# A change to a kernel

A Trainium2 kernel in raw Bass. Each change is traced through the code before it is run; then its result is given, and at the end why.

## The inputs

From the reference program:

~~~python
kernel_name = 'mk_seq_preln_d1_jaxref_r8_34bab7'
~~~

The reference program's inputs, by name, type and shape:

~~~text
L0_attn_x: float32 [2, 2048, 128]
L0_attn_in_W: float32 [128, 128]
L0_attn_in_b: float32 [128]
L0_attn_log_dt: float32 [128]
L0_attn_C: float32 [128, 32, 2]
L0_attn_log_A_real: float32 [128, 32]
L0_attn_A_imag: float32 [128, 32]
L0_attn_D_skip: float32 [128]
L0_attn_glu_W: float32 [256, 128]
L0_attn_glu_b: float32 [256]
L0_attn_out_W: float32 [128, 128]
L0_attn_out_b: float32 [128]
L0_ffn_router_w: float32 [128, 14]
L0_ffn_rms_w: float32 [14, 128]
L0_ffn_w1: float32 [14, 128, 256]
L0_ffn_w2: float32 [14, 256, 128]
L0_ffn_rms_w_s: float32 [2, 128]
L0_ffn_w1_s: float32 [2, 128, 256]
L0_ffn_w2_s: float32 [2, 256, 128]
~~~

## The kernel

This version passes the check below. Parts that the changes do not touch are left out, as marked.

~~~python
from contextlib import ExitStack
import numpy as np
import concourse.bass as bass
from concourse import mybir
F32 = mybir.dt.float32
U32 = mybir.dt.uint32
ALU = mybir.AluOpType
ACT = mybir.ActivationFunctionType
AX = mybir.AxisListType
P = 128
LN_EPS = 1e-5
RMS_EPS = 1.1920929e-07
PI = float(np.pi)
MAGIC = 12582912.0
LOG2E = float(np.log2(np.e))
LN2_HI = 0.693359375
LN2_LO = float(np.log(2.0) - 0.693359375)
TWO_PI = 6.2831850
FACT = [1.0, 1.0, 2.0, 6.0, 24.0, 120.0, 720.0, 5040.0, 40320.0, 362880.0]
def build_kernel(nc, x, in_w, in_b, log_dt, c_par, log_a, a_imag, d_skip, glu_w, glu_b,
                 out_w, out_b, router_w, rms_w, w1, w2, rms_ws, w1s, w2s, out):
    B, L, D = x.shape
    N = a_imag.shape[1]
    NT = B * L // P
    NC = L // P
    NPAIR = D // 2
    NG, HG = 4, D // 4
    PG = HG // 2
    NX = D // 4
    E, ES, HID = w1.shape[0], w1s.shape[0], w1.shape[2]
    EA, HC = E + ES, HID // P
    TOKENS = B * L
    ROUTES = 2 * TOKENS
    STEP = 6
    NBLK = -(-(ROUTES // P + E - 1) // STEP) * STEP
    UNROLL = 2 * STEP
    LOOPS = (NBLK - STEP) // UNROLL
    LOADS = NBLK - STEP + UNROLL
    RB = TOKENS // P + 1
    NULL = E * RB
    NROW = (NULL + 1) * P
    ROW = D + 2
    NOWHERE = 1 << 20
# ... lines 44 to 55 stand in the diff
        def sb(name, shape, dt=F32):
            return ctx.enter_context(nc.sbuf_tensor(name, shape, dt))
        def sem(name):
            return ctx.enter_context(nc.semaphore(name))
        bank = [ctx.enter_context(nc.psum_tensor(f"bank{i}", [P, 512], F32)) for i in range(8)]
        x_sb = sb("x_sb", [P, NT, D])
        xn = sb("xn", [P, NT, D])
        xnT = sb("xnT", [P, 2, 512])
        u = sb("u", [P, D, NT])
        v1 = sb("v1", [P, D, 2, N])
        v2 = sb("v2", [P, NPAIR, P])
        area = sb("area", [P, 13312])
        v2_flat = v2[:].rearrange("p q s -> p (q s)")
        xn_flat = xn[:].rearrange("p i d -> p (i d)")
        abb = [a_.rearrange("p (h c) -> p h c", h=HG) for a_ in
               (area[:, 0:2048], area[:, 2048:4096], xn_flat[:, 0:2048], xn_flat[:, 2048:4096])]
        mag = area[:, 4096:8192].rearrange("p (g m) -> p g m", g=NG)
        trig = [t_.rearrange("p (r m) -> p r m", r=2) for t_ in
                (area[:, 8192:10240], area[:, 10240:12288], area[:, 0:2048], area[:, 2048:4096])]
        rnd = area[:, 12288:13312]
        s_bd = sb("s_bd", [P, NPAIR, 2, NT])
        st = sb("st", [P, 2, NX, NT])
        v1_flat = v1[:].rearrange("p h r n -> p (h r n)")
        hank = [h_.rearrange("p (h t) -> p h t", h=HG)
                for h_ in (area[:, 8192:12288], xn_flat, area[:, 0:4096], area[:, 4096:8192])]
        yq = area[:, 0:4096]
# ... lines 82 to 87 left out
        sg = v2_flat[:, 6144:7168].rearrange("p (z m) -> p z m", z=2)
        ga = v2_flat[:, 7168:8192].rearrange("p (z m) -> p z m", z=2)
        hx = area[:, 0:NT * 2 * ROW].rearrange("p (i k c) -> p i k c", i=NT, k=2)
        u_flat = u[:].rearrange("p h c -> p (h c)")
        lg, lgm, gt = [u_flat[:, 64 * i:64 * i + TILES * E].rearrange("p (i e) -> p i e", e=E) for i in range(3)]
        oh, sel = [u_flat[:, 192 + 128 * i:192 + 128 * i + 2 * TILES * E].rearrange("p (k i e) -> p k i e", k=2, e=E)
                   for i in range(2)]
        seen, upto, first = [u_flat[:, 448 + 128 * i:448 + 128 * i + (TILES + 1) * E].rearrange("p (e i) -> p e i", e=E)
                             for i in range(3)]
        best = u_flat[:, 896:896 + 8 * TILES].rearrange("p (i n) -> p i n", i=TILES)
        which = u_flat[:, 960:960 + 8 * TILES].bitcast(U32).rearrange("p (i n) -> p i n", i=TILES)
        x2T = u_flat[:, 2048:3072].rearrange("p (z m) -> p z m", z=2)
        w2h = u_flat[:, 3584:4096].rearrange("p (e d) -> p e d", e=ES * HC)
        ended = u_flat[:, 1024:1024 + E]
        cols = u_flat[:, 1056:1058]
# ... lines 103 to 109 stand in the diff
        yl = area[:, 0:8192].rearrange("p (k i d) -> p k i d", k=2, i=NT)
        ident = sb("ident", [P, P])
        exch = sb("exch", [P, P])
        srow = sb("srow", [P, 1])
        halfpi = sb("halfpi", [P, 1])
        zero = sb("zero", [P, 1])
        spare = sb("spare", [P, 1])
        inb_bc = sb("inb_bc", [P, D])
        outb_bc = sb("outb_bc", [P, D])
        glub = sb("glub", [P, 2])
        dskip = sb("dskip", [P, NG])
        wnat = v2[:, NPAIR - 4:NPAIR, :]
        wT = sb("wT", [P, 4, P])
        p33 = sb("p33", [P, N + 1])
        z33 = sb("z33", [P, N + 1])
# ... lines 125 to 149 left out
        stats = sb("stats", [P, NT, 6])
        mv = sb("mv", [P, NT, 2])
        ve = sb("ve", [P, NT])
        wsum = sb("wsum", [P, 1])
        rstdr = sb("rstdr", [P, NT])
        shift = sb("shift", [P, CH, 4])
        glubh = sb("glubh", [P, 1])
        rs0 = sb("rs0", [P, NT])
        rs1 = sb("rs1", [P, NT])
        rstd = sb("rstd", [P, NT])
        nmr = sb("nmr", [P, NT])
        rs2 = sb("rs2", [P, NT])
        rs1p = sb("rs1p", [P, NT])
        cbig_flat = cbig[:].rearrange("p q m -> p (q m)")
        upper, ones = cbig_flat[:, 0:P], cbig_flat[:, P:2 * P]
        iota_e, region = cbig_flat[:, 256:256 + E], cbig_flat[:, 272:272 + E]
        xinit = sb("xinit", [P, ROW])
# ... lines 167 to 173 stand in the diff
        gsum = sb("gsum", [P, TILES])
        e14 = [sb(f"e14_{i}", [P, E]) for i in range(4)]
        pos = area[:, 12824:12888].bitcast(U32).rearrange("p (k i) -> p k i", k=2)
        etab = sb("etab", [P, NBLK + STEP], U32)
# ... lines 178 to 185 stand in the diff
        kp_dram = nc.dram_tensor("kp_dram", [NG * P, 256], F32, kind="Internal")
        par_in = sem("par_in")
        x_in = [sem(f"x_in{g}") for g in range(4)]
        w_in = sem("w_in")
        b_in = sem("b_in")
        const_ready = sem("const_ready")
        pool_step = sem("pool_step")
        dve_step = sem("dve_step")
        act_step = sem("act_step")
        ab_ready = sem("ab_ready")
        ab_out = sem("ab_out")
        abb_in = [sem(f"abb_in{g}") for g in range(NG)]
        abb_used = sem("abb_used")
        turns_ready = sem("turns_ready")
        psin_ready = sem("psin_ready")
# ... lines 201 to 260 left out
        ids_ready = sem("ids_ready")
# ... lines 262 to 284 left out
        so_ps = sem("so_ps")
        so_added = sem("so_added")
        rows_out = sem("rows_out")
        xs_in = [sem(f"xs_in{z}") for z in range(UNROLL)]
# ... lines 289 to 296 left out
        yb_out = [sem(f"yb_out{z}") for z in range(STEP)]
        low_in = [sem(f"low_in{c}") for c in range(CH // 2)]
# ... lines 299 to 301 left out
        def in_bank(u_):
            if WOVEN <= u_ < SH_FIRST:
# ... lines 304 to 323 left out
        def _(sp):
# ... lines 325 to 328 left out
            def load_x(g):
                sp.dma_start(x_sb[:, 8 * g:8 * g + 8, :], x_tok[:, 8 * g:8 * g + 8, :]).then_inc(x_in[g], 16)
# ... lines 331 to 364 left out
            for e in range(0, SP_PADS, 4):
                _, ends = nc.values_load_multi_w_load_instructions(
                    ptab[0:1, e:min(e + 4, SP_PADS)], engines=[mybir.EngineType.SP], min_val=0, max_val=(NULL - 1) * P)
                for r in ends:
                    sp.dma_start(xs_dram.ap()[bass.ds(r, P), :], xinit[:]).then_inc(pads_out, 16)
            sp.wait_ge(btab_ready, 1)
            sp.wait_ge(pads_out, 16 * (E + 1))
            xs_rows = xs_dram.ap().rearrange("(b p) c -> p b c", p=P)
            def load_rows(first, z0, routed=None, n=4):
                _, places = nc.values_load_multi_w_load_instructions(
                    btab[0:1, bass.ds(first, n)], engines=[mybir.EngineType.SP], min_val=0, max_val=NULL)
                if routed is not None:
                    sp.wait_ge(rows_out, routed)
                for z, r in enumerate(places, z0):
                    sp.dma_start(xs[:, z, :], xs_rows[:, bass.ds(r, 1), :]
                                 .rearrange("p b c -> p (b c)")).then_inc(xs_in[z], 16)
            for z in range(0, UNROLL, 4):
# ... lines 382 to 388 stand in the diff
            with sp.Fori(0, LOOPS - 1) as it:
                for z in range(0, UNROLL, 4):
                    sp.wait_ge(yb_ready, it * UNROLL + (z + 4 + 2))
                    load_rows(it * UNROLL + (UNROLL + z), z)
            sp.wait_ge(yb_ready, (LOOPS - 1) * UNROLL + 4 + 2)
            load_rows(LOOPS * UNROLL, 0)
            sp.wait_ge(yb_ready, (LOOPS - 1) * UNROLL + 6 + 2)
            load_rows(LOOPS * UNROLL + 4, 4, n=2)
            for z in range(STEP, STEP + 4):
                sp.wait_ge(xs_in[z], 16 * LOOPS)
                sp.nop().then_inc(xs_in[z], 16)
            for z, r in enumerate(low):
                sp.wait_ge(yb_out[z], r)
            for c in range(CH // 2):
                rows = slice(8 * c, 8 * c + 8)
                sp.dma_start(yl[:, 0, rows], y_tok[:, 0, rows]).then_inc(low_in[c], 16)
            for z, r in enumerate(high):
                sp.wait_ge(yb_out[z], r)
            for c in range(CH):
                rows = slice(4 * c, 4 * c + 4)
                sp.dma_start(yl[:, 1, rows], y_tok[:, 1, rows]).then_inc(high_in[c], 16)
            out_tok = out.rearrange("b (c p) d -> p (b c) d", p=P)
            for c in range(CH):
                rows = slice(4 * c, 4 * c + 4)
                sp.wait_ge(sum_ready, c + 1)
                sp.dma_start(out_tok[:, rows], x_sb[:, rows]).then_inc(out_done, 16)
# ... lines 415 to 421 stand in the diff
            g_ = nc.gpsimd
            steps = [0]
            def link(ins):
                steps[0] += 1
                ins.then_inc(pool_step, 1)
                pool.wait_ge(pool_step, steps[0])
            link(g_.memset(ident[:], 0.0))
            link(g_.affine_select(out=ident[:], in_=ident[:], compare_op=ALU.not_equal, fill=1.0,
                                  base=0, pattern=[[-1, P]], channel_multiplier=1))
            link(g_.memset(exch[:], 0.0))
            link(g_.affine_select(out=exch[:], in_=exch[:], compare_op=ALU.not_equal, fill=1.0,
                                  base=-(P - 1), pattern=[[1, P]], channel_multiplier=1))
            link(g_.iota(srow[:], pattern=[[0, 1]], base=0, channel_multiplier=1,
                         allow_small_or_imprecise_dtypes=True))
            g_.memset(halfpi[:], PI / 2)
            link(g_.memset(zero[:], 0.0))
            g_.memset(dskip[:], 0.0).then_inc(dskip_zero, 1)
            link(g_.memset(xinit[:], 0.0))
            g_.memset(xinit[:, D:D + 1].bitcast(U32), NOWHERE).then_inc(xinit_ready, 1)
            link(g_.memset(cbig[:], 0.0))
            g_.engine_nop().then_inc(const_ready, 1)
            tt, ts = g_.tensor_tensor, g_.tensor_scalar
# ... lines 444 to 490 left out
            g_.engine_nop().then_inc(q_ready, 1)
            pool.wait_ge(u_ps, 8)
            g_.memset(ksb, 0.0).then_inc(ksb_zero, 1)
            pool.wait_ge(k_ps, NG)
            link(g_.memset(ones, 1.0))
            link(g_.affine_select(out=upper, in_=ones, compare_op=ALU.is_gt, fill=0.0,
                                  base=0, pattern=[[1, P]], channel_multiplier=-1))
            g_.iota(iota_e, pattern=[[1, E]], base=0, channel_multiplier=0, allow_small_or_imprecise_dtypes=True)
            g_.iota(region, pattern=[[RB * P, E]], base=0, channel_multiplier=0,
                    allow_small_or_imprecise_dtypes=True).then_inc(iota_ready, 1)
            pool.wait_ge(y_ps, 1)
            pool.wait_ge(b_in, 48)
            pool.wait_ge(x0_ready, 2)
            for g in range(4):
                rows = slice(8 * g, 8 * g + 8)
                g_.tensor_tensor(x_sb[:, rows], x_sb[:, rows], outb_bc[:].unsqueeze(1).broadcast_to([P, 8, D]),
# ... lines 507 to 513 stand in the diff
            g_.memset(first[:, :, 0:1], 0.0).then_inc(iota_ready, 1)
            pool.wait_ge(ids_ready, 1)
            for c in range(CH):
                pool.wait_ge(hx_ready, c + 1)
                pool.wait_ge(pos_ready, c + 1)
                for i in range(TILES * c, TILES * c + TILES):
                    for k in range(2):
                        pool.indirect_dma_start(out=xs_dram.ap(), out_offset=bass.IndirectOffsetOnAxis(ap=pos[:, k, i:i + 1], axis=0),
                                                in_=hx[:, i, k, :], in_offset=None, bounds_check=NROW - 1,
                                                oob_is_err=False).then_inc(rows_out, 16)
            last_row = pool.to_reg(ROUTES - 1)
# ... lines 525 to 531 stand in the diff
            with pool.Fori(0, LOOPS) as it:
# ... lines 533 to 539 stand in the diff
            steps = [0]
            def link(ins):
                steps[0] += 1
                ins.then_inc(dve_step, 1)
                dve.wait_ge(dve_step, steps[0])
            v.memset(s_bd[:], 0.0).then_inc(sbd_zero, 1)
            dve.wait_ge(w_in, 48)
            link(v.tensor_reduce(out=wsum[:], in_=wnat[:, 0, :], axis=AX.X, op=ALU.add))
            link(v.tensor_scalar(wsum[:], wsum[:], 1.0 / D, None, ALU.mult))
            v.tensor_scalar(wnat[:, 0, :], wnat[:, 0, :], wsum[:, 0:1], None, ALU.subtract).then_inc(centred, 1)
            dve.wait_ge(par_in, 64)
            link(v.tensor_scalar(p33[:], p33[:], -87.0, 88.0, ALU.max, ALU.min))
            link(v.tensor_scalar(z33[:], p33[:], LOG2E, MAGIC + 127.0, ALU.mult, ALU.add))
            link(v.tensor_scalar(q33[:], z33[:], -(MAGIC + 127.0), None, ALU.add))
            link(v.scalar_tensor_tensor(out=r33[:], in0=q33[:], scalar=-LN2_HI, in1=p33[:], op0=ALU.mult, op1=ALU.add))
            link(v.scalar_tensor_tensor(out=r33[:], in0=q33[:], scalar=-LN2_LO, in1=r33[:], op0=ALU.mult, op1=ALU.add))
# ... lines 556 to 559 left out
            link(v.tensor_scalar(z33[:].bitcast(U32), z33[:].bitcast(U32), 23, None, ALU.logical_shift_left))
# ... lines 561 to 565 left out
            link(v.tensor_scalar(fr[:, 1, :], ab[:, 1, :], float(P), None, ALU.mult))
            link(v.tensor_scalar(frq[:], fr[:], MAGIC, None, ALU.add))
            link(v.tensor_scalar(frq[:], frq[:], -MAGIC, None, ALU.add))
            link(v.tensor_tensor(fr[:], fr[:], frq[:], ALU.subtract))
            v.tensor_scalar(frq[:].bitcast(U32), fr[:].bitcast(U32), 0x7FFFFFFF, None, ALU.bitwise_and).then_inc(turns_ready, 1)
# ... lines 571 to 574 left out
            def ln_stats(g):
                dve.wait_ge(x_in[g], 16)
                for i in range(8 * g, 8 * g + 8):
                    last = v.bn_stats(stats[:, i, :], x_sb[:, i, :])
                link(last)
            def ln_scale():
# ... lines 581 to 586 left out
                link(v.scalar_tensor_tensor(out=y1, in0=y2, scalar=1.0 / D, in1=y1, op0=ALU.mult, op1=ALU.add))
                link(v.tensor_scalar(ve[:], y1, LN_EPS, None, ALU.add))
                link(v.tensor_scalar(y0.bitcast(U32), ve[:].bitcast(U32), -0.5, RSQRT_SEED, ALU.mult, ALU.add))
# ... lines 590 to 600 left out
            def reversed_roots():
                dve.wait_ge(rev_ps, 1)
                link(v.tensor_copy(rstdr[:], bank[0][:, 0:NT]))
            def table_args(g):
# ... lines 605 to 610 left out
                link(v.tensor_scalar(rv, f, srow[:, 0:1], MAGIC, ALU.mult, ALU.add))
                link(v.tensor_scalar(rnd, rnd, -MAGIC, None, ALU.add))
# ... lines 613 to 615 left out
                v.tensor_scalar(trig[g][:, 0].bitcast(U32), trig[g][:, 1].bitcast(U32), 0x7FFFFFFF, None,
# ... lines 617 to 656 left out
            def weigh_states(g):
                dve.wait_ge(b_ps, g + 1)
                x_ = slice(8 * g, 8 * g + 8)
                shape = [P, 2, 8, NT]
# ... lines 661 to 688 left out
            for i in range(25, NT):
                last = v.tensor_scalar(x_sb[:, i, :], x_sb[:, i, :], rs1p[:, i:i + 1], nmr[:, i:i + 1], ALU.mult, ALU.add)
# ... lines 691 to 701 left out
            def over_experts(a):
                return a.unsqueeze(2).broadcast_to([P, TILES, E])
            after, nb, cnb, wgt = [x_[:] for x_ in e14]
# ... lines 705 to 709 left out
            def chunk_step(c, r, unit):
                norm, routes = c < CH, 0 <= r < CH
                if norm:
                    k = slice(TILES * c, TILES * c + TILES)
                    src, y0, tmp, root = vars2[:, c], root0[:, c], roott[:, c], roots[:, c]
                if routes:
                    kr = slice(TILES * r, TILES * r + TILES)
                    dve.wait_ge(r_ps, r + 1)
                    v.tensor_tensor(lg, bank[1][:, 0:TILES * E].rearrange("p (i e) -> p i e", e=E),
                                    over_experts(roots[:, r, 1]), ALU.mult)
                    v.drain()
                    for i in range(TILES):
                        v.max(best[:, i, :], lg[:, i, :])
                if norm:
                    dve.wait_ge(o_ps, c + 1)
                    v.tensor_tensor(x_sb[:, k], bank[4][:].rearrange("p (i d) -> p i d", i=TILES), x_sb[:, k],
                                    ALU.add).then_inc(x2_ready, 1)
                v.drain()
                if routes:
# ... lines 729 to 732 left out
                    for i in range(TILES):
                        v.max_index(which[:, i, :], best[:, i, :], lg[:, i, :])
                if norm:
                    for i in range(TILES * c, TILES * c + TILES):
                        v.bn_stats(stats[:, i, :], x_sb[:, i, :])
# ... lines 738 to 740 left out
                if routes:
                    chosen = which[:, :, 0:2].rearrange("p i k -> p k i").unsqueeze(3).broadcast_to([P, 2, TILES, E])
                    v.tensor_tensor(oh, iota_e.unsqueeze(1).unsqueeze(1).broadcast_to([P, 2, TILES, E]), chosen, ALU.is_equal)
                if norm:
                    for i in range(TILES * c, TILES * c + TILES):
                        v.bn_aggr(mv[:, i, :], stats[:, i, :])
                v.drain()
                if routes:
                    v.tensor_tensor(seen[:, :, 1:TILES + 1].rearrange("p e i -> p i e"), oh[:, 0], oh[:, 1], ALU.add)
                if norm:
                    v.tensor_scalar(vars2[:, c, 1], mv[:, k, 1], LN_EPS, None, ALU.add)
                    v.tensor_scalar(vars2[:, c, 0], mv[:, k, 1], 1.0 + RMS_EPS, RMS_EPS * LN_EPS, ALU.mult, ALU.add)
                v.drain()
                if routes:
                    v.tensor_tensor_scan(upto.rearrange("p e i -> p (e i)"), first.rearrange("p e i -> p (e i)"),
                                         seen.rearrange("p e i -> p (e i)"), 0.0, ALU.mult, ALU.add)
                if norm:
                    v.tensor_scalar(y0.bitcast(U32), src.bitcast(U32), -0.5, RSQRT_SEED, ALU.mult, ALU.add)
# ... lines 759 to 765 stand in the diff
                    v.scalar_tensor_tensor(out=tmp, in0=src, scalar=-0.703952253, in1=y0, op0=ALU.mult, op1=ALU.mult)
                    v.drain()
                    v.tensor_tensor(tmp, tmp, y0, ALU.mult)
                    v.drain()
                    v.scalar_tensor_tensor(out=y0, in0=tmp, scalar=1.68191391, in1=y0, op0=ALU.add, op1=ALU.mult)
                if routes:
                    if not norm:
# ... lines 773 to 782 stand in the diff
                if r == CH - 1:
                    dve.wait_ge(count_ps, 1)
                    v.tensor_copy(after, bank[1][:, 0:E])
                v.drain()
                if r == CH - 1:
                    v.tensor_copy(ptab[0:1], after[0:1]).then_inc(ptab_ready, 1)
                if routes:
                    with nc.allow_low_precision(reason="the sums are whole numbers"):
                        v.tensor_reduce(pos[:, :, kr], sel, AX.X, ALU.add)
                    dve.wait_ge(ex_ready, r + 1)
                    v.tensor_reduce(total[:], gt, AX.X, ALU.add)
                if norm:
                    v.tensor_tensor(tmp, src, y0, ALU.mult)
                v.drain()
                if routes:
# ... lines 798 to 806 left out
                if routes:
                    v.reciprocal(hx[:, kr, 0, D + 1], gsum[:])
# ... lines 809 to 811 left out
                if routes:
                    v.tensor_tensor(hx[:, kr, 1, D + 1], hx[:, kr, 0, D + 1], e2[:], ALU.mult).then_inc(pos_ready, 1)
# ... lines 814 to 818 left out
            def add_looped(u_):
                dve.wait_ge(so_ps, u_ + 1)
                row = x_sb[:, bass.ds(u_, 1), :].rearrange("p i d -> p (i d)")
                v.tensor_tensor(row, bank[7][:, P:P + D], row, ALU.add).then_inc(so_added, 1)
            def add_group(u_, n):
                dve.wait_ge(so_ps, u_ + n)
                v.tensor_tensor(x_sb[:, u_:u_ + n], bank[out_bank(u_)][:, out_at(u_):out_at(u_) + P * n]
                                .rearrange("p (i d) -> p i d", i=n), x_sb[:, u_:u_ + n], ALU.add).then_inc(so_added, n)
            dve.wait_ge(rwm_ps, 1)
            v.scalar_tensor_tensor(out=rw[:], in0=bank[1][:, 0:E], scalar=-1.0 / D, in1=rw[:],
# ... lines 829 to 832 left out
            for i in range(CH + 1):
# ... lines 834 to 836 left out
                if 3 <= i < CH:
                    add_group(i - 3, 1)
# ... lines 839 to 843 left out
            v.tensor_scalar(nb, nb, MAGIC, None, ALU.add)
            v.drain()
            v.tensor_scalar(nb, nb, -MAGIC, None, ALU.add)
            v.drain()
            v.tensor_tensor_scan(cnb, ones[:, 0:E], nb, 0.0, ALU.mult, ALU.add)
            v.tensor_scalar(wgt, nb, -1.0, float(RB), ALU.mult, ALU.add)
            v.drain()
            v.tensor_scalar(wgt[:, E - 1:E], nb[:, E - 1:E], 0.0, float(2 * NULL), ALU.mult, ALU.add)
            v.tensor_scalar(ended, cnb, srow[:, 0:1], None, ALU.is_le)
            v.drain()
            v.tensor_reduce(cols[:, 0:1], ended[:, 0:E - 1], AX.X, ALU.add)
            v.tensor_tensor(nb, ended, wgt, ALU.mult)
            v.drain()
            v.tensor_reduce(cols[:, 1:2], nb, AX.X, ALU.add)
            v.drain()
            v.tensor_tensor(cols[:, 1:2], cols[:, 1:2], srow[:], ALU.add).then_inc(cols_ready, 1)
            dve.wait_ge(rows_ps, 1)
# ... lines 861 to 873 stand in the diff
            v.engine_nop().then_inc(yb_ready, 2)
            def fetch_weights(at, z):
                r = dve.value_load(etab[0:1, bass.ds(at, 1)], min_val=0, max_val=(E - 1) * HID)
                v.tensor_copy(wc[:, z % STEP], v1_flat.rearrange("p (w m) -> p w m", w=2)[:, :, bass.ds(r, HID)]).then_inc(wc_ready, 1)
            dve.wait_ge(w1_ready, CH)
            dve.wait_ge(ew2_in, 16 * 2 * HC)
            fetch_weights(0, 0)
            fetch_weights(1, 1)
            add_group(WOVEN - 3, 3)
# ... lines 883 to 913 stand in the diff
        def _(act):
            a = nc.scalar
            steps = [0]
            def link(ins):
                steps[0] += 1
                ins.then_inc(act_step, 1)
                act.wait_ge(act_step, steps[0])
            act.dma_start(wnat[:, 0, :], in_w).then_inc(w_in, 16)
            act.dma_start(wnat[:, 1:3, :], glu_w.rearrange("(c p) h -> p c h", p=P)).then_inc(w_in, 16)
            act.dma_start(wnat[:, 3, :], out_w).then_inc(w_in, 16)
            act.dma_start(inb_bc[:], in_b.partition_broadcast(P)).then_inc(b_in, 16)
            act.dma_start(outb_bc[:], out_b.partition_broadcast(P)).then_inc(b_in, 16)
            act.dma_start(glub[:], glu_b.rearrange("(c p) -> p c", p=P), allow_slow_non_contiguous=True).then_inc(b_in, 16)
            act.dma_start(rmsn[0:E, :], rms_w).then_inc(rms_in, 16)
            act.dma_start(rmsn[E:EA, :], rms_ws).then_inc(rms_in, 16)
# ... lines 929 to 950 left out
            a.activation(mag128[:], ab[:, 0, :], ACT.Exp, scale=float(P))
# ... lines 952 to 971 left out
            def add_norm(lo, hi):
                for i in range(lo, hi):
                    last = a.activation(x_sb[:, i, :], x_sb[:, i, :], ACT.Identity, bias=nmr[:, i:i + 1],
# ... lines 975 to 1036 left out
            def normalise(c):
                act.wait_ge(scale_ready, c + 1)
                k = slice(4 * c, 4 * c + 4)
                for i in range(4):
                    last = a.activation(hx[:, 4 * c + i, 0, 0:D], x_sb[:, 4 * c + i, :], ACT.Identity,
# ... lines 1042 to 1044 left out
                a.copy(hx[:, k, 1, 0:D], hx[:, k, 0, 0:D]).then_inc(hx_ready, 1)
# ... lines 1046 to 1053 left out
            def tanh_shared(u_):
                act.wait_ge(sh_ps, u_ + 1)
                if u_ >= 3:
                    act.wait_ge(so_ps, u_ - 2)
# ... lines 1058 to 1095 left out
            def silu_shared(u_, z):
                act.wait_ge(sh_ps, u_ + 1)
                a.activation(ysh[:, z % 2].rearrange("p e m -> p (e m)"), bank[6][:], ACT.Silu).then_inc(sh_ready, 1)
# ... lines 1099 to 1101 left out
            for u_ in range(WOVEN, SH_FIRST):
                act.wait_ge(sh_ps, u_ + 1)
                act.wait_ge(so_ps, u_ - 2)
                a.activation(half[u_ % 3].rearrange("p e m -> p (e m)"), bank[in_bank(u_)][:], ACT.Silu).then_inc(sh_ready, 1)
                e = SP_PADS + u_ - WOVEN
                if e < E:
                    if e == SP_PADS:
                        act.wait_ge(ptab_ready, 1)
                    r = act.value_load(ptab[0:1, e:e + 1], min_val=0, max_val=(NULL - 1) * P)
                    act.dma_start(xs_dram.ap()[bass.ds(r, P), :], xinit[:]).then_inc(pads_out, 16)
            a.nop().then_inc(xt_ready, 2)
            a.nop().then_inc(act_ready, 2)
            def copy_xsT(q, p):
                act.wait_ge(xt_ps, q + 1)
                act.wait_ge(hid_ps, q + 1)
                a.copy(xsT[:, p % 3], bank[p % 2][:, 0:2 * P]).then_inc(xt_ready, 1)
            def silu(q, p):
                act.wait_ge(hid_ps, q + 4)
                act.wait_ge(yb_ps, q + 1)
                a.activation(act_sb[:, p % 3], bank[2 + p % 2][:], ACT.Silu).then_inc(act_ready, 1)
            copy_xsT(0, 0)
            copy_xsT(1, 1)
            silu(0, 0)
# ... lines 1125 to 1137 stand in the diff
            pe.wait_ge(const_ready, 1)
            pe.wait_ge(w_in, 48)
            pe.wait_ge(centred, 1)
            for c in range(4):
                last = tr(bank[4][:, P * c:P * c + P], wnat[:, c, :], ident[:])
            last.then_inc(wT_ps, 1)
            def turn_x(i):
                if i % 2 == 0:
                    pe.wait_ge(x_in[i // 2], 16)
                if i >= 2:
                    pe.wait_ge(xnT_ready, i - 1)
                for c in range(4):
                    last = mm(bank[i % 2][:, P * c:P * c + P], x_sb[:, 4 * i + c, :], exch[:], start=True, stop=True)
                last.then_inc(xnT_ps, 1)
            def project_in(i):
# ... lines 1153 to 1195 left out
            for i in range(8):
                if i < 7:
                    turn_x(i + 1)
                if i == 6:
                    pe.wait_ge(xnT_ready, 7)
                    pe.wait_ge(scaled, 1)
                    mm(bank[0][:, 0:NT], exch[:], rstd[:], start=True, stop=True).then_inc(rev_ps, 1)
# ... lines 1203 to 1277 left out
            def turn_h0(c):
# ... lines 1279 to 1282 left out
                for q in range(4):
                    last = tr(bank[0][:, P * q:P * q + P], hx[:, 4 * c + q, 0, 0:D], ident[:])
                last.then_inc(hT_ps, 1)
            def turn_x2(c):
# ... lines 1287 to 1289 left out
                if c >= 4:
                    pe.wait_ge(so_added, c - 3)
                for q in range(4):
                    last = tr(bank[5][:, P * q:P * q + P], x_sb[:, 4 * c + q, :], ident[:])
                last.then_inc(x2T_ps, 1)
            def route(c):
# ... lines 1296 to 1299 left out
                for i in range(TILES):
                    last = mm(bank[1][:, E * i:E * i + E], x2T[:, c % 2, P * i:P * i + P], rw[:], start=True, stop=True)
                last.then_inc(r_ps, 1)
            def count_routes(c):
# ... lines 1304 to 1306 left out
                here = bank[7][:, 0:TILES * E]
                mm(here, upper, seen[:, :, 1:TILES + 1].rearrange("p e i -> p i e"), start=True, stop=False)
                mm(here, ones, upto[:, :, 0:TILES].rearrange("p e i -> p i e"), start=False, stop=True).then_inc(rank_ps, 1)
# ... lines 1310 to 1330 left out
            def shared_out(u_):
                if u_ < WOVEN:
                    pe.wait_ge(gated, u_ + 1)
                    pe.wait_ge(x2T_ready, min(u_ + 4, CH))
                    if u_ == WOVEN - 3:
                        pe.wait_ge(so_added, u_)
# ... lines 1337 to 1342 left out
                elif u_ == WOVEN + 8:
                    pe.wait_ge(so_added, WOVEN)
                for e in range(ES * HC):
                    last = mm(bank[out_bank(u_)][:, out_at(u_):out_at(u_) + D], half[u_ % 3][:, e, :],
                              w2h[:, e, :] if u_ < WOVEN else w2_sb[:, E + e // HC, e % HC, :],
                              start=(e == 0), stop=(e == ES * HC - 1))
                last.then_inc(so_ps, 1)
# ... lines 1350 to 1352 left out
            for i in range(CH + 1):
# ... lines 1354 to 1369 left out
                if i == CH:
                    mm(bank[1][:, 0:E], ones, upto[:, :, TILES], start=True, stop=True).then_inc(count_ps, 1)
# ... lines 1372 to 1392 left out
            for u_ in range(WOVEN + 1, SH_FIRST):
                shared_out(u_)
                if u_ + 3 < SH_FIRST:
                    shared_in(u_ + 3)
            pe.wait_ge(sh_ready, SH_FIRST)
            pe.wait_ge(x2_ready, CH)
            def shared_in_loop(u_):
                pe.wait_ge(sh_ready, u_)
                for e in range(ES * HC):
                    last = mm(bank[6][:, P * e:P * e + P], w1_sb[:, E + e // HC, P * (e % HC):P * (e % HC) + P],
                              h0T[:, bass.ds(u_ * P, P)], start=True, stop=True)
                last.then_inc(sh_ps, 1)
            def shared_out_loop(u_, z):
                pe.wait_ge(sh_ready, u_ + 1)
                for e in range(ES * HC):
                    last = mm(bank[7][:, P:P + D], ysh[:, z % 2, e, :],
                              w2_sb[:, E + e // HC, e % HC, :], start=(e == 0), stop=(e == ES * HC - 1))
# ... lines 1410 to 1416 stand in the diff
                pe.wait_ge(xt_ready, q + 1)
                for j in range(2):
                    last = tr(bank[p % 2][:, P * j:P * j + P], xs[:, (2 * p + j) % UNROLL, 0:D], ident[:])
                last.then_inc(xt_ps, 1)
            def first_matrix(q, p):
                pe.wait_ge(xt_ready, q + 3)
                pe.wait_ge(wc_ready, q * 2 + 2)
                pe.wait_ge(act_ready, q + 1)
                for j in range(2):
                    for c in range(HC):
                        last = mm(bank[2 + p % 2][:, HID * j + P * c:HID * j + P * c + P],
                                  wc[:, (2 * p + j) % STEP, 1, P * c:P * c + P], xsT[:, p % 3, P * j:P * j + P],
                                  start=True, stop=True)
                last.then_inc(hid_ps, 1)
            def second_matrix(q, p, kept=None):
                pe.wait_ge(act_ready, q + 3)
                if kept is not None:
                    pe.wait_ge(yb_ready, kept)
                for j in range(2):
                    for c in range(HC):
                        last = mm(bank[4 + p % 2][:, D * j:D * j + D], act_sb[:, p % 3, HID * j + P * c:HID * j + P * c + P],
                                  wc[:, (2 * p + j) % STEP, 0, P * c:P * c + P], start=(c == 0), stop=(c == HC - 1))
# ... lines 1439 to 1449 stand in the diff
                    turn_rows(it * (UNROLL // 2) + (g + 2), it * 16 + 16 * (1 + 2 * (g + 2) // UNROLL), g + 2)
# ... lines 1451 to 1460 stand in the diff
def kernel(**inputs):
    import concourse.bacc as bacc
    from concourse.bass_utils import run_bass_kernel_spmd
    nc = bacc.Bacc("TRN2", target_bir_lowering=False, num_devices=1)
    arrays, args = {}, []
    for name in _INS:
        a = np.ascontiguousarray(inputs[name])
        arrays[f"in_{name}"] = a
        args.append(nc.dram_tensor(f"in_{name}", a.shape, mybir.dt.from_np(a.dtype), kind="ExternalInput").ap())
    out = nc.dram_tensor("out_x", (2, 2048, 128), F32, kind="ExternalOutput").ap()
    build_kernel(nc, *args, out)
    r = run_bass_kernel_spmd(nc, [arrays], core_ids=[0])
    return r.results[0]["out_x"]
~~~

## The check

Each version is built for the chip and then run in the instruction-level simulator with its race detector on. The run must end, and the outputs must be finite and agree with the reference within bounds. A version can fail by a data race, a semaphore race, a deadlock, NaN or inf, wrong values, a read of memory that it has not written, or a refusal by the build. The simulator fills memory that was never written with NaN and refuses most reads of bytes that still belong to an earlier tile.

## Change 1, to the kernel above

~~~diff
--- before.py
+++ after.py
@@ -44,12 +44,13 @@
     CH = NT // 4
     TILES = 4
     RSQRT_SEED = float(0x5F1FFFF9)
-    SH_FIRST, SH_LOOP = 20, 2
+    SH_FIRST, SH_FILL, SH_LOOP = 18, 2, 2
+    SH_BASE = SH_FIRST + SH_FILL
     WOVEN = 8
     SP_PADS = E - 4
     IN_BANKS, OUT_BANKS = (2, 0, 6), (3, 4, 5)
     HALF = NC // 2
-    assert SH_FIRST + SH_LOOP * LOOPS == NT
+    assert SH_BASE + SH_LOOP * LOOPS == NT
     assert (NBLK - STEP) % UNROLL == 0 and (B, L, D, N) == (2, 2048, 128, 32) and (E, ES, HID) == (14, 2, 256)
     ctx = ExitStack()
     with ctx:
@@ -103,7 +104,7 @@
         xs = area[:, NT * 2 * ROW:NT * 2 * ROW + UNROLL * ROW].rearrange("p (z c) -> p z c", z=UNROLL)
         xsT = xn_flat[:, 0:768].rearrange("p (z c) -> p z c", z=3)
         act_sb = xn_flat[:, 768:2304].rearrange("p (z c) -> p z c", z=3)
-        yb = area[:, 11032:11032 + STEP * D].rearrange("p (z c) -> p z c", z=STEP)
+        yb = u_flat[:, 1088:1088 + UNROLL * D].rearrange("p (z c) -> p z c", z=UNROLL)
         ysh = area[:, 11800:12824].rearrange("p (z e m) -> p z e m", z=2, e=ES * HC)
         half = [ysh[:, 0], ysh[:, 1], u_flat[:, 3072:3584].rearrange("p (e m) -> p e m", e=ES * HC)]
         wc = v2_flat[:, 5120:8192].rearrange("p (z w c) -> p z w c", z=STEP, w=2)
@@ -167,7 +168,7 @@
         rw = sb("rw", [P, E])
         rmsn = st[0:EA, 1, 24:28, :].rearrange("p x c -> p (x c)")
         rmsT = sb("rmsT", [P, EA])
-        ybi = sb("ybi", [P, STEP])
+        ybi = u_flat[:, 2640:2640 + UNROLL]
         less = sb("less", [P, TILES])
         e2 = sb("e2", [P, TILES])
         total = sb("total", [P, TILES])
@@ -178,8 +179,8 @@
         btab = sb("btab", [P, LOADS], U32)
         ptab = sb("ptab", [P, E], U32)
         last_of = area[:, 12888:12888 + 2 * STEP].rearrange("p (k z) -> p k z", k=2)
-        falls = area[:, 12904:12904 + TILES]
-        ltab = sb("ltab", [P, 2, STEP], U32)
+        higher = area[:, 12912:12912 + 2 * TILES].rearrange("p (i k) -> p i k", k=2)
+        ltab = area[:, 12920:12920 + 2 * STEP].bitcast(U32).rearrange("p (k z) -> p k z", k=2)
         xs_dram = nc.dram_tensor("xs_dram", [NROW, ROW], F32, kind="Internal")
         y_dram = nc.dram_tensor("y_dram", [ROUTES, D], F32, kind="Internal")
         ab_dram = nc.dram_tensor("ab_dram", [D, 2 * N], F32, kind="Internal")
@@ -382,7 +383,7 @@
                 load_rows(z, z, 16 * 2 * NT if z == 0 else None)
             def written(k, least):
                 _, counts = nc.values_load_multi_w_load_instructions(
-                    ltab[0:1, k], engines=[mybir.EngineType.SP], min_val=16 * (least // STEP), max_val=16 * (NBLK // STEP))
+                    ltab[0:1, k], engines=[mybir.EngineType.SP], min_val=32 * (least // UNROLL), max_val=32 * (LOOPS + 1))
                 return counts
             sp.wait_ge(ltab_ready, 1)
             low, high = written(0, TOKENS // P), written(1, ROUTES // P)
@@ -415,7 +416,7 @@
             for z in range(UNROLL):
                 sp.wait_ge(xs_in[z], 16 * (LOOPS + (z < STEP + 4)))
             for z in range(STEP):
-                sp.wait_ge(yb_out[z], 16 * (NBLK // STEP))
+                sp.wait_ge(yb_out[z], 32 * (LOOPS + (z < STEP // 2)))
             sp.wait_ge(out_done, 16 * CH)
         @block.gpsimd
         def _(pool):
@@ -507,7 +508,7 @@
                                  ALU.add).then_inc(r0_ready, 1)
             pool.wait_ge(yq_ps, 8)
             ids = hx[:, :, :, D:D + 1].bitcast(U32).rearrange("p i k o -> p i (k o)")
-            g_.iota(ids, pattern=[[1, NT], [TOKENS, 2]], base=0, channel_multiplier=NT).then_inc(ids_ready, 1)
+            g_.iota(ids, pattern=[[1, NT], [0, 2]], base=0, channel_multiplier=NT).then_inc(ids_ready, 1)
             pool.wait_ge(t0_ps, NG)
             g_.iota(seen[:, :, 0], pattern=[[RB, E]], base=0, channel_multiplier=0, allow_small_or_imprecise_dtypes=True)
             link(g_.memset(first, 1.0))
@@ -525,7 +526,7 @@
             def send_block(z):
                 pool.indirect_dma_start(out=y_dram.ap(), out_offset=bass.IndirectOffsetOnAxis(ap=ybi[:, z:z + 1].bitcast(U32), axis=0),
                                         in_=yb[:, z, :], in_offset=None, bounds_check=last_row,
-                                        oob_is_err=False).then_inc(yb_out[z], 16)
+                                        oob_is_err=False).then_inc(yb_out[z // 2], 16)
             for z in range(STEP):
                 pool.wait_ge(yb_ready, z + 1 + 2)
                 send_block(z)
@@ -533,7 +534,7 @@
                 for z in range(UNROLL):
                     pool.wait_ge(yb_ready, it * UNROLL + (STEP + z + 1 + 2))
                     g_.sem_inc(pool_turn, 1)
-                    send_block(z % STEP)
+                    send_block((STEP + z) % UNROLL)
         @block.vector
         def _(dve):
             v = nc.vector
@@ -759,7 +760,7 @@
                 v.drain()
                 if routes:
                     v.tensor_copy(seen[:, :, 0], upto[:, :, TILES]).then_inc(m_ready, 1)
-                    v.tensor_tensor(falls, which[:, :, 0], which[:, :, 1], ALU.is_gt)
+                    v.tensor_tensor(higher, which[:, :, 0:2], which[:, :, 1::-1], ALU.is_gt)
                 if c == CH:
                     gate_shared(WOVEN - 2)
                 if norm:
@@ -773,10 +774,8 @@
                         v.drain()
                     if r == 0:
                         dve.wait_ge(ids_ready, 1)
-                    for j in range(2):
-                        slot_id = hx[:, kr, j, D:D + 1].bitcast(U32).rearrange("p i o -> p (i o)")
-                        v.scalar_tensor_tensor(out=slot_id, in0=falls, scalar=float(TOKENS * (1 - 2 * j)), in1=slot_id,
-                                               op0=ALU.mult, op1=ALU.add)
+                    slot_id = hx[:, kr, :, D:D + 1].bitcast(U32).rearrange("p i k o -> p i (k o)")
+                    v.scalar_tensor_tensor(out=slot_id, in0=higher, scalar=float(TOKENS), in1=slot_id, op0=ALU.mult, op1=ALU.add)
                     dve.wait_ge(rank_ps, r + 1)
                     slot = bank[7][:, 0:TILES * E].rearrange("p (i e) -> p i e", e=E).unsqueeze(1).broadcast_to([P, 2, TILES, E])
                     v.tensor_tensor(sel, oh, slot, ALU.mult)
@@ -861,13 +860,13 @@
             v.tensor_scalar(etab[0:1, :], bank[1][0:1, P:P + NBLK + STEP], float(HID), None, ALU.mult)
             v.tensor_scalar(btab[0:1, :], bank[1][0:1, 2 * P:2 * P + LOADS], float(NULL), None, ALU.min)
             for k in range(2):
-                v.tensor_scalar(last_of[0:1, k], iota_e[0:1, 0:STEP], cnb[0:1, E - 2 + k:E - 1 + k], -1.0 / STEP,
+                v.tensor_scalar(last_of[0:1, k], iota_e[0:1, 0:UNROLL:2], cnb[0:1, E - 2 + k:E - 1 + k], -1.0 / UNROLL,
                                 ALU.subtract, ALU.mult)
             v.drain()
             v.engine_nop().then_inc(btab_ready, 1)
-            v.tensor_scalar(last_of[0:1], last_of[0:1], (STEP - 1) / STEP - 0.5 + 1.0 / (2 * STEP), MAGIC, ALU.add, ALU.add)
+            v.tensor_scalar(last_of[0:1], last_of[0:1], (UNROLL - 1) / UNROLL - 0.5 + 1.0 / (2 * UNROLL), MAGIC, ALU.add, ALU.add)
             v.drain()
-            v.tensor_scalar(ltab[0:1], last_of[0:1], -MAGIC, 16.0, ALU.add, ALU.mult)
+            v.tensor_scalar(ltab[0:1], last_of[0:1], -MAGIC, 32.0, ALU.add, ALU.mult)
             v.drain()
             v.engine_nop().then_inc(ltab_ready, 1)
             dve.wait_ge(o_ps, CH)
@@ -883,31 +882,43 @@
             fetch_weights(2, 2)
             fetch_weights(3, 3)
             for u_ in range(WOVEN, SH_FIRST, 4):
-                add_group(u_, 4)
+                add_group(u_, min(4, SH_FIRST - u_))
                 if u_ == WOVEN:
                     fetch_weights(4, 4)
                     fetch_weights(5, 5)
             def finish_pair(q, p):
-                row, z = 2 * p % UNROLL, 2 * p % STEP
+                row = z = 2 * p % UNROLL
                 dve.wait_ge(yb_ps, q + 4)
                 v.tensor_copy(ybi[:, z:z + 2].bitcast(U32), xs[:, row:row + 2, D].bitcast(U32))
                 v.tensor_tensor(yb[:, z:z + 2], bank[4 + p % 2][:, 0:2 * D].rearrange("p (j d) -> p j d", j=2),
                                 xs[:, row:row + 2, D + 1:D + 2].broadcast_to([P, 2, D]), ALU.mult).then_inc(yb_ready, 2)
                 for j in range(2):
                     fetch_weights(q * 2 + (STEP + j), z + j)
+            def finish_again(q, p, sent):
+                dve.wait_ge(yb_out[p], sent)
+                finish_pair(q, p)
+            for p in range(STEP):
+                finish_pair(p, p)
+                if 1 <= p <= SH_FILL:
+                    add_looped(SH_FIRST + p - 1)
+            add_looped(SH_BASE)
+            with dve.Fori(0, LOOPS - 1) as it:
+                for p in range(UNROLL // 2):
+                    finish_again(it * (UNROLL // 2) + (STEP + p), p, it * 32 + 32)
+                    if p % 3 == 2:
+                        add_looped(it * SH_LOOP + (SH_BASE + 1 + p // 3))
             for p in range(STEP // 2):
-                finish_pair(p, p)
-            with dve.Fori(0, LOOPS) as it:
-                for p in range(UNROLL // 2):
-                    for j in range(2):
-                        dve.wait_ge(yb_out[(2 * p + j) % STEP], it * (16 * UNROLL // STEP) + 16 * (1 + (2 * p + j) // STEP))
-                    finish_pair(it * (UNROLL // 2) + (STEP // 2 + p), STEP // 2 + p)
-                    if p % 3 == 2:
-                        add_looped(it * SH_LOOP + (SH_FIRST + p // 3))
+                finish_again((LOOPS - 1) * (UNROLL // 2) + STEP + p, p, 32 * LOOPS)
+            add_looped(NT - 1)
+            dve.wait_ge(so_added, NT)
             for c in range(CH):
                 rows = slice(4 * c, 4 * c + 4)
-                dve.wait_ge(low_in[c // 2], 16)
-                link(v.tensor_tensor(x_sb[:, rows], x_sb[:, rows], yl[:, 0, rows], ALU.add))
+                if c % 2 == 0:
+                    dve.wait_ge(low_in[c // 2], 16)
+                last = v.tensor_tensor(x_sb[:, rows], x_sb[:, rows], yl[:, 0, rows], ALU.add)
+            link(last)
+            for c in range(CH):
+                rows = slice(4 * c, 4 * c + 4)
                 dve.wait_ge(high_in[c], 16)
                 v.tensor_tensor(x_sb[:, rows], x_sb[:, rows], yl[:, 1, rows], ALU.add).then_inc(sum_ready, 1)
         @block.scalar
@@ -1125,13 +1136,16 @@
             for p in range(STEP // 2):
                 copy_xsT(p + 2, p + 2)
                 silu(p + 1, p + 1)
+                if p < SH_FILL:
+                    act.wait_ge(so_ps, SH_FIRST + p - 1)
+                    silu_shared(SH_FIRST + p, p)
             with act.Fori(0, LOOPS) as it:
                 for p in range(UNROLL // 2):
                     copy_xsT(it * (UNROLL // 2) + (STEP // 2 + p + 2), STEP // 2 + p + 2)
                     silu(it * (UNROLL // 2) + (STEP // 2 + p + 1), STEP // 2 + p + 1)
                     if p % 3 == 0:
-                        act.wait_ge(so_ps, it * SH_LOOP + (SH_FIRST + p // 3 - 1))
-                        silu_shared(it * SH_LOOP + (SH_FIRST + p // 3), p // 3)
+                        act.wait_ge(so_ps, it * SH_LOOP + (SH_BASE + p // 3 - 1))
+                        silu_shared(it * SH_LOOP + (SH_BASE + p // 3), p // 3)
         @block.tensor
         def _(pe):
             mm, tr = nc.tensor.matmul, nc.tensor.transpose
@@ -1410,7 +1424,6 @@
                 last.then_inc(so_ps, 1)
             pe.nop().then_inc(hid_ps, 3)
             pe.nop().then_inc(yb_ps, 3)
-            pe.wait_ge(so_added, SH_FIRST)
             def turn_rows(q, loads, p):
                 for j in range(2):
                     pe.wait_ge(xs_in[(2 * p + j) % UNROLL], loads)
@@ -1439,11 +1452,18 @@
                 last.then_inc(yb_ps, 1)
             turn_rows(0, 16, 0)
             turn_rows(1, 16, 1)
+            pe.wait_ge(so_added, SH_FIRST)
             first_matrix(0, 0)
             for p in range(STEP // 2):
                 turn_rows(p + 2, 16, p + 2)
                 first_matrix(p + 1, p + 1)
                 second_matrix(p, p, 2 * p if p else None)
+                if p >= 1:
+                    if p >= 2:
+                        pe.wait_ge(so_added, SH_FIRST + p - 1)
+                    shared_out_loop(SH_FIRST + p - 1, p - 1)
+                if p < SH_FILL:
+                    shared_in_loop(SH_FIRST + p)
             with pe.Fori(0, LOOPS) as it:
                 for p in range(UNROLL // 2):
                     g = STEP // 2 + p
@@ -1451,10 +1471,10 @@
                     first_matrix(it * (UNROLL // 2) + (g + 1), g + 1)
                     second_matrix(it * (UNROLL // 2) + g, g, it * UNROLL + 2 * g)
                     if p % 3 == 0:
-                        shared_in_loop(it * SH_LOOP + (SH_FIRST + p // 3))
+                        shared_in_loop(it * SH_LOOP + (SH_BASE + p // 3))
                     if p % 3 == 1:
-                        pe.wait_ge(so_added, it * SH_LOOP + (SH_FIRST + p // 3))
-                        shared_out_loop(it * SH_LOOP + (SH_FIRST + p // 3), p // 3)
+                        pe.wait_ge(so_added, it * SH_LOOP + (SH_BASE + p // 3))
+                        shared_out_loop(it * SH_LOOP + (SH_BASE + p // 3), p // 3)
 _INS = ['L0_attn_x', 'L0_attn_in_W', 'L0_attn_in_b', 'L0_attn_log_dt', 'L0_attn_C', 'L0_attn_log_A_real',
         'L0_attn_A_imag', 'L0_attn_D_skip', 'L0_attn_glu_W', 'L0_attn_glu_b', 'L0_attn_out_W', 'L0_attn_out_b',
         'L0_ffn_router_w', 'L0_ffn_rms_w', 'L0_ffn_w1', 'L0_ffn_w2', 'L0_ffn_rms_w_s', 'L0_ffn_w1_s', 'L0_ffn_w2_s']
~~~

### Trace

1. Hunks in order.
   - Constants: SH_FIRST 18, SH_FILL 2, SH_BASE 20.
   - `yb` moves to u_flat 1088:2624 with 12 slots; `ybi` moves to u_flat 2640:2652.
   - `falls` becomes `higher` at area 12912:12920; `ltab` moves to area 12920:12932.
   - `written` gets new bounds, and the closing SP waits on `yb_out` change.
   - The ids iota uses pattern [0,2]; `send_block` increments `yb_out[z // 2]` and uses slot `(STEP + z) % UNROLL`.
   - `last_of` and `ltab` use UNROLL and 32.
   - DVE is peeled: six first pairs, five loop trips, three last pairs, then two final add passes.
   - ACT and PE run shared units 18 and 19 in the prologue (banks 6, 7). PE's `so_added` wait moves behind two `turn_rows`.

2. Constants. TOKENS 4096, ROUTES 8192, E 14, so NBLK = ceil(77/6)*6 = 78, LOOPS = 6, NT = 32. The assert reads 20 + 2*6 = 32 and holds. DVE pairs: 6 + 5*6 + 3 = 39 = 78/2. The largest `etab` index is 38*2+6+1 = 83, inside NBLK+STEP = 84.

3. Routing ids. Old: slot j gets t + 4096j + falls*4096*(1-2j). New: t + 4096*`higher`, with `higher` = (which0>which1, which1>which0). The two chosen experts are distinct indices, so falls=1 gives (t+4096, t) and falls=0 gives (t, t+4096), the same both ways. The shapes of `higher` and `slot_id` are both [P,4,2]. `which[:, :, 1::-1]` needs a step of -1. Whether the builder's slicing takes it is not printed. A drain stands between the write of `higher` and its read.

4. `ltab`. Are the counts right for pairs? `iota_e[0:1, 0:UNROLL:2]` gives 0,2,..,10, inside E=14. The value is (cnb-2p)/12 + 11/12 - 1/2 + 1/24, rounded: ceil((cnb-2p)/12), since the fraction stays within ±0.46. Pair p holds blocks 12v+2p and 12v+2p+1, so that is the number of visits needed, times 32. Low with cnb=32: p=0 gives 3, p=5 gives ceil(22/12)=2, i.e. 64, the declared minimum 32*(32//12). High with 64: p=5 gives 5, and 32*5 matches. Maximum cnb 77: p=2 gives 7, p=3 gives 6; pairs 0..2 do receive seven visits and 3..5 six. The closing SP wait `32 * (LOOPS + (z < STEP // 2))` agrees. SP reads `ltab` only after `ltab_ready`, which follows a drain, and `yl` covers only area 0:8192.

5. `yb_out` as a semaphore. Two scatters now add 16 each to one counter. The DMA page warns that two DMAs sharing one semaphore can fill each other's count. Every wait is a multiple of 32, which is both scatters of a visit. Can the next visit's increments help? Its sends wait on `yb_ready`, which follows `dve.wait_ge(yb_out[p], sent)`. First: `it*32+32` = 32 after one visit. it=4: 160 after five. Tail: 192 after six. So no later increment can be mixed in, for SP's register waits as well.

6. `yb` slots. DVE fills 0..11 fresh in the first six pairs, then each slot is rewritten behind its own wait. Pool sends 0..5, then `(6+z)%12` = 6..11,0..5, with `yb_ready` target it*12+6+z+3: for z=0, it=0 that is 9, reached as 10 after pair 3. Block 6 is in slot 6, so the slot matches. `fetch_weights` keeps `z % STEP`; with z=2p, 2p%6 equals the block's wc slot.

7. Aliases of u_flat. `x2T` is 2048:3072 and overlaps `yb` and `ybi`. The printed x2T readers are PE matmuls issued before the experts. The first `finish_pair` waits for `yb_ps` 4, a later PE matmul; the TensorE page states that matmuls complete in program order. `half[2]` starts at 3072, `cols` ends at 1058. Other aliases of 1088:2048 would lie in left-out lines; none is printed.

8. The moved `so_added` wait. `turn_rows(0)` and `(1)` write banks 0 and 1 before `so_added` 18. Bank 0 is an input bank read by ACT, and `pe.wait_ge(sh_ready, SH_FIRST)` covers that. Bank 1 was read by DVE for `etab` and `btab`; xs_in follows SP's `btab_ready`, which follows the drain. OUT banks are 3,4,5, first rewritten by first_matrix(0,0) (2) and (1) (3), both after the moved wait. Banks of units below WOVEN are covered by the wait on `so_added` WOVEN at unit 16, still reached since 16 < 18. `min(4, SH_FIRST - u_)` makes the groups 4, 4, 2.

9. Shared units 18, 19. PE p=0: shared_in(18), `sh_ready` 18. ACT p=0: `so_ps` 17, so units to 16 are done; silu writes ysh[0]=half[0], last read by unit 15. ACT p=1: `so_ps` 18, writes half[1], last read by unit 16. PE p=1: shared_out(18) into bank 7, shared_in(19) needing `sh_ready` 19. PE p=2: `so_added` 19, then shared_out(19). In the loop: `so_added` 20 before unit 20, which is add_looped(19). ACT `so_ps` 19 before silu(20) overwrites ysh[0], read by unit 18. All close.

10. Deadlock search. DVE p=1: finish(1), add(18), which needs PE's shared_out(18) in PE p=1; PE p=2 needs `wc_ready` 8, given by finish(0). DVE p=2: finish(2) needs second_matrix(2), add(19) follows it. PE trip 0 p=2: first_matrix(6) needs `wc_ready` 14, finish(3). PE p=4 needs `so_added` 21: add(20) follows finish(5), which needs second_matrix(5) at PE p=2. Middle: PE it=1 p=1 needs `so_added` 22, add(21) after finish(8), and `yb_ready` 20 = 2+2*9. Last: PE it=5 p=4 needs 31: add(30) after finish(35), second_matrix(35) at it=5 p=2. Then finish 36..38 and add(31). No cycle appears.

11. Final adds. `dve.wait_ge(so_added, NT)` orders add_looped(31) and the earlier rows with the low pass. The even-c wait on `low_in[c // 2]` covers both chunks of 8 rows. `link(last)` waits on the last low add; the PSUM page calls the VectorE queue strict FIFO, so the earlier adds finish before it. The high pass then touches settled rows.

12. Weighing. No fault was followed to failure. The riskiest new access is the twelve-slot `yb` rewritten while scatters may still read it, closed by `dve.wait_ge(yb_out[p], sent)`. What remains is a reversed slice the builder might refuse and unseen users of u_flat 1088:2048. The forecast is a pass.

Verdict before the run: it passes the check (chance of passing: 82 in 100).

### Result

The version passed the check. It also gave the right result on a Trainium2 chip.

## Why change 1 passed

A near version failed with a data race:

~~~text
RaceCondition: Single-core race (core 0)
READ(x_sb) without proper synchronization with prior op WRITE(x_sb) which is DVE instruction #817, but this READ is only synchronized with DVE instructions through #808.
Prior Instruction I-3060 : DVE TensorTensor wait:S[so_ps]>=32 out=[dt.float32@x_sb_set+3968:[[4096, 128], [1, 128]]] in=[dt.float32@bank7_set+128:[[512, 128], [1, 128]], dt.float32@x_sb_set+3968:[[4096, 128], [1, 128]]] op=AluOpType.add  update:S[so_added]++1
[cut]
~~~

From that version to this one:

~~~diff
--- before.py
+++ after.py
@@ -911,4 +911,5 @@
                 finish_again((LOOPS - 1) * (UNROLL // 2) + STEP + p, p, 32 * LOOPS)
             add_looped(NT - 1)
+            dve.wait_ge(so_added, NT)
             for c in range(CH):
                 rows = slice(4 * c, 4 * c + 4)
~~~

The easiest place to break was the last shared row. `add_looped(NT - 1)` writes row 31 of `x_sb`, and the low pass at c = 7 reads and rewrites rows 28 to 31 on the same Vector engine.

The near version lacks only `dve.wait_ge(so_added, NT)`. Its message names the writer: a DVE add with `wait:S[so_ps]>=32`, output offset 3968 = 31 * 128, incrementing `so_added`. The reader is not named; it is likely the c = 7 low add. That version never waits for the writer's increment before the low pass, and `low_in` reports loads of `yl` only.

The rule is from the VectorE page and the message: program order on one Vector engine does not make a read after a write safe; a semaphore wait does. Here `so_added` reaches 32 only after all row adds.

In the starting kernel each low add was wrapped in `link`, so the waits for c = 0 to 6 stood between the row-31 add and its reader. The change keeps one `link(last)` after all low adds, too late for that read, so the new wait replaces them.

The trace in hindsight. The forecast was right. Step 11 decided it: it quotes the wait and says it orders `add_looped(31)` with the low pass.

Step 8 is false in "OUT banks are 3,4,5, first rewritten by first_matrix(0,0) (2)": bank 2 is an input bank, and banks 4 and 5 are first rewritten by `second_matrix`, also after the moved wait.

Step 11 takes completion from "strict FIFO", which the PSUM page says of the queues without stating completion order; its conclusion passed the checker. Step 12 ranks `yb` reuse as riskiest, while the near version broke on `x_sb`.

Step 7 leaves unseen users of u_flat open and step 3 the reversed slice; the build and the checked run settle both. The remaining counts hold on recounting.

To carry over. When per-step waits on one Vector queue are thinned to a single later wait, check which earlier write each read had been ordered behind by them, and that a completion wait still stands before that read.
